# A change to a kernel

A Trainium2 kernel in raw Bass. Each change is traced through the code before it is run; then its result is given, and at the end why.

## The inputs

From the reference program:

~~~python
kernel_name = 'mk_vit_tower_postln_d1_tok_img768_r4_eac02f'
~~~

The reference program's inputs, by name, type and shape:

~~~text
x: float32 [16, 96, 96, 3]
L0_tok_W: float32 [768, 192]
L0_tok_b: float32 [192]
L0_attn_w_qkv: float32 [2304, 192]
L0_attn_w_out: float32 [192, 768]
L0_attn_b_out: float32 [192]
L0_attn_scale: float32 [12]
L0_ffn_Wr: float32 [192, 8]
L0_ffn_br: float32 [8]
L0_ffn_Wgu: float32 [8, 192, 384]
L0_ffn_bgu: float32 [8, 384]
L0_ffn_Wd: float32 [8, 192, 192]
L0_ffn_bd: float32 [8, 192]
~~~

## The kernel

This version passes the check below. Parts that the changes do not touch are left out, as marked.

~~~python
import math
import concourse.bass as bass
from concourse import mybir
from contextlib import ExitStack
D = 192
DA, DB = 128, 64
PD, NC = 768, 6
B, SEQ = 16, 36
T = B * SEQ
TH = T // 2
H, DH = 12, 64
NP = H // 2
E, FI = 8, 192
NPAIR = E // 2
NT = 3 * NPAIR
# ... lines 16 to 29 left out
ALPHA, LIMIT = 1.702, 7.0
GLU_LIMIT = LIMIT / (1.0 + math.exp(-ALPHA * LIMIT))
MASKED = -2.0 ** 126
C_TOKB, C_BOUT, C_SCALE, C_BR, C_BGU, C_IOTA, C_WR, C_BD = 0, 2, 4, 10, 18, 42, 50, 66
C_SMALL = C_BD + D
TS = [324, 252]
TO = [0, 324]
TM = max(TS)
ZN = [3, 2]
ZS = [TS[a] // ZN[a] for a in range(2)]
# ... lines 40 to 47 left out
def vit_layer(nc, xw_in, w_qkv_a, w_qkv_b, w_out, w_gu_a, w_gu_b, w_down, small, out):
# ... lines 49 to 53 left out
    with ctx:
        def sb(name, shape, dt=f32):
            return ctx.enter_context(nc.sbuf_tensor(name, shape, dt))
        def sem(name):
            return ctx.enter_context(nc.semaphore(name))
        def f(ap):
            return ap.bitcast(f32)
# ... lines 61 to 71 left out
        V = reg_x[:, 0:NG * PD].rearrange("p (g n) -> p g n", g=NG)
        reg_q = sb("reg_q", [128, 2 * NP * T])
        qk = reg_q[:, :].rearrange("p (m n) -> p m n", m=2 * NP)
        glu = reg_q[:, 0:4 * TM].rearrange("p (s n) -> p s n", s=4)
        upw = reg_q[:, 4 * TM:8 * TM].rearrange("p (s n) -> p s n", s=4)
        zT = reg_q[:, 3456:3456 + 2 * TM].rearrange("p (k n) -> p k n", k=2)
        res = reg_q[:, 4224:4224 + 5 * D].rearrange("p (j n) -> p j n", j=5)
        zs = reg_q[:, 5376:5376 + 3 * D].rearrange("p (j n) -> p j n", j=3)
# ... lines 80 to 86 left out
        wout = sb("wout", [128, NP, D])
        sm = sb("sm", [128, C_SMALL])
        hT = sb("hT", [128, 3, T], f32r)
        hb = sb("hb", [128, 2, T])
        rnorm = sb("rnorm", [128, 2, T])
        oT = sb("oT", [128, 2, NP, GRP])
        mask_lf = rnorm[:, 0, 0:GRP]
        mask_rf = rnorm[:, 1, 0:HB * GRP]
        reg_h = sb("reg_h", [128, 2 * (D + DB)])
        h1 = reg_h[:, :].rearrange("p (a n) -> p a n", a=2)
        filler = reg_h[:, 0:BANK // 2].bitcast(bf16)
        w2T = sb("w2T", [128, T], f32r)
        rows2 = sb("rows2", [128, 2 * E])
        rows1 = sb("rows1", [128, E])
        zstats = sb("zstats", [128, 3, 6])
        zmv = sb("zmv", [128, 2, 3, 2])
        zvar = sb("zvar", [128, 2, 3])
        zrstd = sb("zrstd", [128, 2, 3])
        znb = sb("znb", [128, 3])
        znb1 = sb("znb1", [128, 1])
        ident = sb("ident", [128, 128])
        fold = sb("fold", [128, 128])
# ... lines 109 to 116 stand in the diff
        bup1 = sb("bup1", [128, NT])
        tbo = sb("tbo", [128, 2])
        small_eps = sb("small_eps", [128, 1])
        warm = sb("warm", [128, 1])
        half = sb("half", [128, 1])
        euler = sb("euler", [128, 1])
        mx_r = sb("mx_r", [128, 2, 6], f32r)
        psum_e = sb("psum_e", [128, 2, 6])
        rinv = sb("rinv", [128, 2, 6])
        stats = sb("stats", [128, 6])
        mv = sb("mv", [128, 2])
        var_e = sb("var_e", [128, 1])
        rstd = sb("rstd", [128, 1])
        lg = sb("lg", [128, 8])
# ... lines 131 to 134 left out
        far = sb("far", [128, 2, 8])
        p2 = sb("p2", [128, 2])
        w2 = sb("w2", [128, 3, 128])
        ps = ctx.enter_context(nc.psum_tensor("ps", [128, 8, BANK], f32))
# ... lines 139 to 144 left out
        def o_tiles(g):
# ... lines 146 to 148 left out
            return qk[:, NP:2 * NP, o:o + SIZES[g]]
        def o_stationary(i, m):
            if i < LATE:
                return oT[:, i % 2, m, 0:TSIZES[i]]
            o = TOFFS[i] - TOFFS[LATE]
            return qk[:, NP + m, o:o + TSIZES[i]]
        W_BATCH = [(0, 1, 2), (3, 4)]
# ... lines 156 to 158 left out
        (s_small, s_wo, s_out, s_rows, s_onehot, s_rawa, s_lgb, s_smlo, s_xb, s_w1hi, s_w1lo) = [
            sem(n) for n in ("s_small", "s_wo", "s_out", "s_rows", "s_onehot", "s_rawa", "s_lgb", "s_smlo", "s_xb", "s_w1hi", "s_w1lo")]
        (s_filler, s_fill, s_sel, s_const, s_smprep, s_smhi, s_xhi, s_xlo, s_whi, s_wlod, s_wlop, s_tok, s_hthi, s_htlo, s_hb,
         s_qk, s_sq, s_raw, s_ssq, s_ssk, s_fold, s_root, s_eps0, s_rec0, s_r0, s_nln, s_r, s_v, s_vev, s_qn, s_kn0, s_kn,
         s_s, s_mx, s_sub, s_e, s_sum, s_rinv, s_p, s_pt, s_ptev, s_pv, s_oev, s_op,
         s_st, s_mv, s_ve, s_rstd, s_h1, s_ht, s_h1hi, s_h1lo, s_lgm, s_lg, s_top, s_gap, s_ti, s_idx, s_egap,
         s_rs, s_p1, s_far, s_p2, s_w2, s_wt, s_w2hi, s_w2lo,
         s_gm, s_um, s_bm, s_glu, s_u, s_b, s_act, s_ahi, s_alo, s_alod, s_dn, s_z, s_zd, s_zt, s_zs,
         s_zst, s_zmv, s_zve, s_zrstd, s_znb, s_zr1, s_znb1, s_res) = [
            sem(n) for n in (
                "s_filler s_fill s_sel s_const s_smprep s_smhi s_xhi s_xlo s_whi s_wlod s_wlop s_tok s_hthi s_htlo s_hb "
                "s_qk s_sq s_raw s_ssq s_ssk s_fold s_root s_eps0 s_rec0 s_r0 s_nln s_r s_v s_vev s_qn s_kn0 s_kn "
                "s_s s_mx s_sub s_e s_sum s_rinv s_p s_pt s_ptev s_pv s_oev s_op "
                "s_st s_mv s_ve s_rstd s_h1 s_ht s_h1hi s_h1lo s_lgm s_lg s_top s_gap s_ti s_idx s_egap "
                "s_rs s_p1 s_far s_p2 s_w2 s_wt s_w2hi s_w2lo "
                "s_gm s_um s_bm s_glu s_u s_b s_act s_ahi s_alo s_alod s_dn s_z s_zd s_zt s_zs "
# ... lines 175 to 204 left out
        def slot_read(use):
            n = uses.index(use)
            if n < 4:
                return None
            kind, j = uses[n - 4]
            if kind == "qk" and j < NP:
                return (s_ssq, j) if j else (s_sq, 1)
            if kind == "qk" and j in ACT_RAW:
                return s_rawa, j - ACT_RAW[0] + 1
            if kind == "qk" and j > ACT_RAW[-1]:
                return s_raw, j + 1 - len(ACT_RAW)
            return {"qk": s_raw, "sum": s_root, "v": s_vev}[kind], j + 1
        def s_bank(u):
            return 2 * (u % 2)
        O_BANK = 6
        L_BANK, HT_COL, LG_COL = 7, 0, 480
        ACC = 4
        B_BANK = O_BANK
        def lg_col(g):
            return LG_COL + 16 * (g == NTT - 1)
        def ht_bank(g):
            return O_BANK if g < 2 else L_BANK
        def wt_bank(b):
            return (O_BANK, L_BANK)[b]
        def place(n):
            return n if n < Z0_AT else n + 1
        Z0_AT = NT + 4
        def e_bank(n):
            return 2 * (place(n) % 2)
        Z_BANK0 = 2 * (Z0_AT % 2)
        Z_BANKS1 = (2, 3)
        def z_place(a, i):
            return (Z_BANK0 + i // 2, D * (i % 2)) if a == 0 else (Z_BANKS1[i], 0)
        block = ctx.enter_context(nc.Block())
        @block.sync
        def _(sp):
# ... lines 241 to 244 left out
            sp.dma_start(sm[:, :], small).then_inc(s_small, 16)
            for k in range(len(pieces)):
# ... lines 247 to 250 left out
                if k == 5:
                    sp.dma_start(wout[:, :, :], w_out).then_inc(s_wo, 16)
            for a in range(2):
                for i in range(ZN[a]):
                    sp.wait_ge(*((s_res, i + 1) if a == 0 else (s_res1[i], 1)))
                    o = TO[a] + ZS[a] * i
# ... lines 257 to 259 left out
        def _(pool):
            nc.gpsimd.memset(filler, 0.0).then_inc(s_filler, 1)
            for t, value in ((ident[:, :], 0.0), (fold[:, :], 0.0), (mask_lf, 0.0),
                             (half[:, :], -0.5), (euler[:, :], math.e), (w2[:, :, :], 0.0), (mask_rf, MASKED)):
# ... lines 264 to 269 left out
            nc.gpsimd.affine_select(out=ident[:, :], in_=ident[:, :], compare_op=ALU.not_equal, fill=1.0, base=0,
# ... lines 271 to 278 left out
            def w_lo_full(k):
# ... lines 280 to 283 left out
                nc.gpsimd.tensor_tensor(wd[:, c:c + 4, 256:384], raw[:, :, 0:DA], f(wd[:, c:c + 4, 0:DA]),
                                        ALU.subtract).then_inc(s_wlop, 1)
            def w_lo_tail(k):
                c = 4 * P_WD.index(k)
                raw = raw_piece(k).rearrange("p (c n) -> p c n", c=4)
                nc.gpsimd.tensor_tensor(wd[:, c:c + 4, 192:256], raw[:, :, DA:D], f(wd[:, c:c + 4, 128:192]),
                                        ALU.subtract).then_inc(s_wlop, 1)
            def w_lo(k):
# ... lines 292 to 297 left out
                else:
                    dst = piece_dst(k)
                    if k >= 8:
                        pool.wait_ge(s_v, NG)
                    nc.gpsimd.tensor_tensor(dst[:, 1, :], raw, f(dst[:, 0, :]), ALU.subtract).then_inc(s_wlop, 1)
            def add_square(m):
                pool.wait_ge(s_sq, m + 1)
                if m > 7:
                    pool.wait_ge(s_ssk, m - 7)
                nc.gpsimd.tensor_tensor(ss[:, 1], ss[:, 1], sq[:, m % 3], ALU.add).then_inc(s_ssk, 1)
            pool.wait_ge(s_sel, 7)
            nc.gpsimd.tensor_copy(ident_r[:, :], ident[:, :])
            nc.gpsimd.tensor_tensor(rows2[:, :], ident[:, 0:2 * E], ident[:, 32:32 + 2 * E], ALU.add).then_inc(s_rows, 1)
            nc.gpsimd.tensor_copy(mask_l[:, :], mask_lf)
            nc.gpsimd.tensor_copy(mask_r[:, :], mask_rf).then_inc(s_const, 1)
            pool.wait_ge(s_rows, 1)
# ... lines 314 to 322 stand in the diff
                add_square(m)
            def k_norm(g):
                n, o = SIZES[g], OFFS[g]
                kk = qk[:, NP:2 * NP, o:o + n]
                if g == 1:
                    pool.wait_ge(s_r, 2)
                    pool.wait_ge(s_raw, 12 - len(ACT_RAW))
                    pool.wait_ge(s_rawa, len(ACT_RAW))
                nc.gpsimd.tensor_tensor(kk, kk, rnorm[:, 1:2, o:o + n].to_broadcast([128, NP, n]),
                                        ALU.mult).then_inc(s_kn, 1)
            def probs(u):
                n = SIZES[u // 2]
                pool.wait_ge(s_rinv, u + 1)
                pp = probabilities(u)[0:n, 0:6 * n].rearrange("p (h j) -> p h j", h=6)
                nc.gpsimd.tensor_tensor(pp, pp, rinv[0:n, u % 2, :].unsqueeze(2).to_broadcast([n, 6, n]),
                                        ALU.mult).then_inc(s_p, 1)
# ... lines 339 to 349 left out
            def z_root():
                pool.wait_ge(s_zve, 1)
                nc.gpsimd.tensor_tensor(zrstd[0:ZS[0], 0, :], zvar[0:ZS[0], 0, :], half[0:ZS[0], :].to_broadcast([ZS[0], 3]),
                                        ALU.pow).then_inc(s_zrstd, 1)
            def act_lo(n):
                pool.wait_ge(s_ahi, n + 1)
                w = TS[n // NT]
                nc.gpsimd.tensor_tensor(acts[:, n % NACT, 1, 0:w], act_f[:, n % 4, 0:w], f(acts[:, n % NACT, 0, 0:w]),
                                        ALU.subtract).then_inc(s_alo, 1)
# ... lines 359 to 399 left out
        def _(act):
            def x_hi(c):
                act.wait_ge(s_x[c], 16)
                nc.scalar.activation(xw[:, c, 0, :], xs[:, c, :], ACT.Copy).then_inc(s_xhi, 1)
            def w_hi(k):
                act.wait_ge(*arrival(k))
                raw = raw_piece(k)
                if k in P_WD:
                    c = 4 * P_WD.index(k)
                    dst = wd[:, c:c + 4, 0:D]
                    raw = raw.rearrange("p (c n) -> p c n", c=4)
                else:
                    dst = piece_dst(k)[:, 0, :]
                    if k >= 8:
                        act.wait_ge(s_v, NG)
                nc.scalar.activation(dst, raw, ACT.Copy).then_inc(s_whi, 1)
            for c in range(NAT, NC):
                x_hi(c)
# ... lines 418 to 424 stand in the diff
                act.wait_ge(s_tok, t + 1)
                nc.scalar.activation(two(hT[:, t]), halves(4 + 2 * t), ACT.Identity,
                                     bias=sm[:, C_TOKB + t:C_TOKB + t + 1]).then_inc(s_hthi, 1)
            nc.scalar.activation(piece_dst(1)[:, 0, 256:PD], raw_piece(1)[:, 256:PD], ACT.Copy).then_inc(s_whi, 1)
            def h_bias(t):
                act.wait_ge(s_htlo, t + 1)
                act.wait_ge(s_smprep, 3)
                nc.scalar.activation(two(hb[:, t]), halves(4 + 2 * t), ACT.Identity,
                                     bias=tbo[:, t:t + 1]).then_inc(s_hb, 1)
            h_bias(0)
            h_bias(1)
            def square(m):
                if m < NP:
                    act.wait_ge(s_raw, m + 1)
# ... lines 439 to 442 left out
                if m % NP == 0:
                    dst = two(ss[:, m // NP])
                else:
                    dst = halves(slot["qk", m]) if m < NP else two(sq[:, m % 3])
                nc.scalar.activation(dst, halves(slot["qk", m]), ACT.Square).then_inc(s_sq, 1)
            def raw(m):
                nc.scalar.activation(two(qk[:, m]), halves(slot["qk", m]), ACT.Copy).then_inc(s_rawa, 1)
# ... lines 450 to 462 left out
            def v_evac(g):
# ... lines 464 to 467 left out
                nc.scalar.activation(V[0:n, g].rearrange("p (a n) -> p a n", a=2),
                                     ps[0:n, slot["v", g]:slot["v", g] + 2, 0:PD // 2], ACT.Copy).then_inc(s_vev, 1)
# ... lines 470 to 476 left out
            nc.scalar.activation(warm[:, :], sm[:, C_SCALE:C_SCALE + 1], ACT.Sqrt)
# ... lines 478 to 504 left out
            def pt_evac(u):
# ... lines 506 to 509 left out
                nc.scalar.activation(PT[0:n, u % 2, 0:6 * n].rearrange("p (b n) -> p b n", b=2),
                                     ps[0:n, 4:6, 0:HB * n], ACT.Copy).then_inc(s_ptev, 1)
            def o_evac(u):
                g, j = divmod(u, 2)
                n = SIZES[g]
                act.wait_ge(s_pv, u + 1)
                if g == 2:
                    act.wait_ge(s_op, 1)
                nc.scalar.activation(o_tiles(g)[:, 3 * j:3 * j + 3, :],
                                     ps[:, O_BANK, 0:HB * n].rearrange("p (m n) -> p m n", m=3), ACT.Copy)\
                    .then_inc(s_oev, 1)
            def h1_evac(g):
                n, o = TSIZES[g], TOFFS[g]
                act.wait_ge(s_ht, g + 1)
                nc.scalar.activation(h1T[:, 0:2, o:o + n],
                                     ps[:, ht_bank(g), HT_COL:HT_COL + 2 * n].rearrange("p (k n) -> p k n", k=2),
                                     ACT.Copy).then_inc(s_h1hi, 1)
            def choose(g):
                n = TSIZES[g]
                iota = sm[0:n, C_IOTA:C_IOTA + 8]
                act.wait_ge(s_ti, g + 1)
                if g >= 1:
                    act.wait_ge(s_w2, 2 * g)
                nc.scalar.activation(rt[0:n, 0:2], top_i[0:n, 0:2], ACT.Copy).then_inc(s_idx, 1)
                act.wait_ge(s_idx, g + 1)
                for j in range(2):
                    nc.scalar.activation(far[0:n, j, :], iota, ACT.Abs, bias=rt[0:n, j:j + 1], scale=-1.0)\
                        .then_inc(s_far, 1)
                act.wait_ge(s_p1, g + 1)
                nc.scalar.activation(p2[0:n, :], rt[0:n, 4:6], ACT.Copy, scale=rt[0:n, 3:4]).then_inc(s_p2, 1)
                act.wait_ge(s_far, 2 * g + 2)
                act.wait_ge(s_p2, g + 1)
# ... lines 542 to 549 stand in the diff
                o, n = TOFFS[first], TOFFS[last] + TSIZES[last] - TOFFS[first]
                act.wait_ge(s_wt, last + 1)
                nc.scalar.activation(w2T[:, o:o + n], ps[:, wt_bank(b), 0:n], ACT.Copy).then_inc(s_w2hi, 1)
            def expert(n):
                c = n % NT
                cg = C_BGU + 6 * (c // 3) + c % 3
                act.wait_ge(s_gm, n + 1)
                if n >= 4:
                    act.wait_ge(s_act, n - 3)
                w = TS[n // NT]
                nc.scalar.activation(glu[:, n % 4, 0:w], ps[:, e_bank(n), 0:w], ACT.Gelu_apprx_sigmoid,
                                     bias=sm[:, cg:cg + 1]).then_inc(s_glu, 1)
            def act_hi(n):
                act.wait_ge(s_act, n + 1)
                if n >= NACT:
                    act.wait_ge(s_dn, n - NACT + 1)
                w = TS[n // NT]
                nc.scalar.activation(acts[:, n % NACT, 0, 0:w], act_f[:, n % 4, 0:w], ACT.Copy).then_inc(s_ahi, 1)
# ... lines 568 to 572 left out
            def z_copy(a):
# ... lines 574 to 576 left out
                nc.scalar.activation(zT[:, 0, 0:TS[a]], ps[:, ACC, 0:TS[a]], ACT.Copy).then_inc(s_z, 1)
            def z_evac():
                act.wait_ge(s_zt, 1)
                nc.scalar.activation(zs[0:ZS[0], 0:2, :], ps[0:ZS[0], Z_BANK0, 0:2 * D].rearrange("p (i n) -> p i n", i=2),
                                     ACT.Copy).then_inc(s_zs, 1)
                nc.scalar.activation(zs[0:ZS[0], 2, :], ps[0:ZS[0], Z_BANK0 + 1, 0:D], ACT.Copy).then_inc(s_zs, 1)
            def z_scale_first():
                act.wait_ge(s_znb1, 1)
                nc.scalar.activation(res[0:ZS[1], 3, :], ps[0:ZS[1], Z_BANKS1[0], 0:D], ACT.Identity, bias=znb1[0:ZS[1], :],
# ... lines 586 to 662 left out
        def _(dve):
            def x_lo(c):
                dve.wait_ge(s_x[c], 16)
                dve.wait_ge(s_xhi, c - NAT + 1)
                nc.vector.tensor_tensor(xw[:, c, 1, :], xs[:, c, :], f(xw[:, c, 0, :]), ALU.subtract).then_inc(s_xlo, 1)
            def w_lo(k):
# ... lines 669 to 671 left out
                nc.vector.tensor_tensor(dst[:, 1, :], raw_piece(k), f(dst[:, 0, :]), ALU.subtract).then_inc(s_wlod, 1)
# ... lines 673 to 677 left out
            nc.vector.reciprocal(inv_scale[:, :], sm[:, C_SCALE:C_SCALE + NP]).then_inc(s_smprep, 1)
            nc.vector.tensor_scalar_add(bup1[:, :], sm[:, C_BGU:C_BGU + 2 * NT].rearrange(
                "p (s u k) -> p s u k", s=NPAIR, u=2)[:, :, 1], 1.0).then_inc(s_smprep, 1)
            nc.vector.tensor_tensor(tbo[:, :], sm[:, C_TOKB:C_TOKB + 2], sm[:, C_BOUT:C_BOUT + 2],
# ... lines 682 to 684 left out
            nc.vector.tensor_tensor(piece_dst(1)[:, 1, 0:256], raw_piece(1)[:, 0:256], f(piece_dst(1)[:, 0, 0:256]),
                                    ALU.subtract).then_inc(s_w1lo, 1)
            up = slice(64, 128)
            dve.wait_ge(s_hthi, 1)
            nc.vector.scalar_tensor_tensor(out=two(hT[:, 2]), in0=halves(4), scalar=sm[:, C_TOKB:C_TOKB + 1],
                                           in1=two(f(hT[:, 0])), op0=ALU.add, op1=ALU.subtract).then_inc(s_htlo, 1)
            dve.wait_ge(s_hthi, 2)
            nc.vector.scalar_tensor_tensor(out=two(hT[up, 1]), in0=ps[up, 6:8, 0:TH],
                                           scalar=sm[up, C_TOKB + 1:C_TOKB + 2], in1=two(f(hT[up, 1])),
                                           op0=ALU.add, op1=ALU.subtract).then_inc(s_htlo, 1)
            dve.wait_ge(s_whi, 2)
            nc.vector.tensor_tensor(piece_dst(1)[:, 1, 256:PD], raw_piece(1)[:, 256:PD], f(piece_dst(1)[:, 0, 256:PD]),
                                    ALU.subtract).then_inc(s_wlod, 1)
            def raw(m):
                if m < NP:
                    dve.wait_ge(s_qk, m + 1)
                    nc.vector.tensor_scalar(two(qk[:, m]), halves(slot["qk", m]), inv_scale[:, m:m + 1], None,
                                            ALU.mult).then_inc(s_raw, 1)
# ... lines 703 to 718 left out
            def q_norm(g):
                n, o = SIZES[g], OFFS[g]
                qq = qk[:, 0:NP, o:o + n]
                if g == 0:
                    dve.wait_ge(s_r0, 1)
                    dve.wait_ge(s_raw, NP)
                elif g == 1:
                    dve.wait_ge(s_r, 1)
                nc.vector.tensor_tensor(qq, qq, rnorm[:, 0:1, o:o + n].to_broadcast([128, NP, n]),
                                        ALU.mult).then_inc(s_qn, 1)
# ... lines 729 to 734 left out
            def first_k():
                kk = qk[:, NP:2 * NP, 0:GRP]
# ... lines 737 to 739 left out
                nc.vector.tensor_tensor(kk, kk, rnorm[:, 1:2, 0:GRP].to_broadcast([128, NP, GRP]),
                                        ALU.mult).then_inc(s_kn0, 1)
            dve.wait_ge(s_smprep, 3)
            raw(0)
            for m in range(1, 12):
                if m not in ACT_RAW:
                    raw(m)
                if 2 <= m <= NP:
# ... lines 748 to 782 left out
            def ln1_stats(g):
                n = TSIZES[g]
                dve.wait_ge(s_op, g + 1)
                if g >= 1:
                    dve.wait_ge(s_h1, 2 * g)
                statistics(g, ps[0:n, L_BANK, 0:D], s_st, s_mv, s_ve)
            def ln1(g):
# ... lines 790 to 793 left out
                nc.vector.tensor_scalar(h1[0:n, g % 2, 0:D], ps[0:n, L_BANK, 0:D], mv[0:n, 0:1], rstd[0:n, 0:1],
                                        ALU.subtract, ALU.mult).then_inc(s_h1, 1)
                nc.vector.tensor_scalar(h1[0:n, g % 2, D:D + DB], ps[0:n, L_BANK, DA:D], mv[0:n, 0:1], rstd[0:n, 0:1],
                                        ALU.subtract, ALU.mult).then_inc(s_h1, 1)
            def h1_lo(g):
                n, o = TSIZES[g], TOFFS[g]
                dve.wait_ge(s_h1hi, g + 1)
                nc.vector.tensor_tensor(h1T[:, 2, o:o + n], ps[:, ht_bank(g), HT_COL:HT_COL + n], f(h1T[:, 0, o:o + n]),
                                        ALU.subtract).then_inc(s_h1lo, 1)
                nc.vector.tensor_tensor(h1T[up, 1, o:o + n], ps[up, ht_bank(g), HT_COL + n:HT_COL + 2 * n],
                                        f(h1T[up, 1, o:o + n]), ALU.subtract).then_inc(s_h1lo, 1)
            def read_logits(g):
# ... lines 806 to 810 left out
                nc.vector.tensor_tensor(lgb[0:n, :], ps[0:n, ht_bank(g), c + 8:c + 16], sm[0:n, C_BR:C_BR + 8],
# ... lines 812 to 815 left out
            def rank(g):
# ... lines 817 to 822 left out
                nc.vector.tensor_scalar(rt[0:n, 2:3], top[0:n, 1:2], top[0:n, 0:1], None, ALU.subtract)\
                    .then_inc(s_gap, 1)
                nc.vector.max_index(top_i[0:n, :], top[0:n, :], lg[0:n, :]).then_inc(s_ti, 1)
            def router_weights(g):
# ... lines 827 to 829 left out
                nc.vector.tensor_scalar(rt[0:n, 7:8], rt[0:n, 3:4], -1.0, -1.0, ALU.mult, ALU.add).then_inc(s_rs, 1)
                dve.wait_ge(s_rs, 2 * g + 2)
                nc.vector.reciprocal(rt[0:n, 4:6], rt[0:n, 6:8]).then_inc(s_p1, 1)
            def w2_lo(b):
                first, last = W_BATCH[b][0], W_BATCH[b][-1]
                o, n = TOFFS[first], TOFFS[last] + TSIZES[last] - TOFFS[first]
                dve.wait_ge(s_w2hi, b + 1)
                nc.vector.tensor_tensor(w2T[32:48, o:o + n], ps[32:48, wt_bank(b), 0:n],
                                        f(w2T[32:48, o:o + n]), ALU.subtract).then_inc(s_w2lo, 1)
            def up_in(n):
                c = n % NT
                dve.wait_ge(s_um, n + 1)
                if n >= 4:
                    dve.wait_ge(s_act, n - 3)
                w = TS[n // NT]
                nc.vector.tensor_scalar(upw[:, n % 4, 0:w], ps[:, e_bank(n) + 1, 0:w], bup1[:, c:c + 1], LIMIT + 1,
                                        ALU.add, ALU.min).then_inc(s_u, 1)
            def weigh(n):
                dve.wait_ge(s_bm, n + 1)
                dve.wait_ge(s_u, n + 1)
                w = TS[n // NT]
                nc.vector.scalar_tensor_tensor(out=upw[:, n % 4, 0:w], in0=upw[:, n % 4, 0:w], scalar=1.0 - LIMIT,
                                               in1=ps[:, B_BANK, 0:w], op0=ALU.max, op1=ALU.mult).then_inc(s_b, 1)
            def expert_in(n):
                up_in(n)
                weigh(n)
                expert_act(n)
            def expert_act(n):
                dve.wait_ge(s_glu, n + 1)
                dve.wait_ge(s_b, n + 1)
                if n >= 4:
                    dve.wait_ge(s_alo, min(n - 3, LAST_LO))
                w = TS[n // NT]
                nc.vector.scalar_tensor_tensor(out=act_f[:, n % 4, 0:w], in0=glu[:, n % 4, 0:w], scalar=GLU_LIMIT,
                                               in1=upw[:, n % 4, 0:w], op0=ALU.min, op1=ALU.mult).then_inc(s_act, 1)
            def act_lo(n):
                dve.wait_ge(s_ahi, n + 1)
                w = TS[n // NT]
                nc.vector.tensor_tensor(acts[:, n % NACT, 1, 0:w], act_f[:, n % 4, 0:w], f(acts[:, n % NACT, 0, 0:w]),
                                        ALU.subtract).then_inc(s_alod, 1)
            def z_tail(a):
# ... lines 871 to 873 left out
                nc.vector.tensor_copy(zT[:, 1, 0:TS[a]], ps[:, ACC + 1, 0:TS[a]]).then_inc(s_zd, 1)
            def z_tile(a, i):
                if a == 0:
                    return zs[0:ZS[0], i, :]
                return ps[0:ZS[1], Z_BANKS1[i], 0:D]
# ... lines 879 to 896 left out
            def ln2_bias_first():
                dve.wait_ge(s_zr1, 1)
                nc.vector.scalar_tensor_tensor(out=znb1[0:ZS[1], :], in0=zmv[0:ZS[1], 1, 0, 0:1], scalar=-1.0,
                                               in1=zrstd[0:ZS[1], 1, 0:1], op0=ALU.mult, op1=ALU.mult).then_inc(s_znb1, 1)
            def ln2_scale(i):
                dve.wait_ge(s_zr1, i + 1)
                nc.vector.tensor_scalar(res[0:ZS[1], 3 + i, :], z_tile(1, i), zmv[0:ZS[1], 1, i, 0:1],
                                        zrstd[0:ZS[1], 1, i:i + 1], ALU.subtract, ALU.mult).then_inc(s_res1[i], 1)
# ... lines 905 to 931 left out
            nc.vector.tensor_copy(onehot[:, :].rearrange("p (e n) -> p e n", e=E),
                                  rows1[:, :].unsqueeze(2).to_broadcast([128, E, 128])).then_inc(s_onehot, 1)
# ... lines 934 to 971 left out
            for n in range(9, 2 * NT):
# ... lines 973 to 991 left out
                if n == NT + 10:
                    dve.wait_ge(s_zrstd, 1)
                    nc.vector.scalar_tensor_tensor(out=znb[0:ZS[0], :], in0=zmv[0:ZS[0], 0, :, 0], scalar=-1.0,
                                                   in1=zrstd[0:ZS[0], 0, :], op0=ALU.mult, op1=ALU.mult).then_inc(s_znb, 1)
# ... lines 996 to 1006 left out
        def _(pe):
            mm = nc.tensor.matmul
            def keep_warm(n):
                for _ in range(n):
                    mm(ps[:, 3, :], filler[:, 0:128], filler, start=True, stop=True)
            pe.wait_ge(s_filler, 1)
            keep_warm(6)
            for c in range(NAT):
                pe.wait_ge(s_x[c], 16)
                for a in range(2):
                    if c == 0 and a == 1:
                        pe.wait_ge(s_xb, 16)
                    for t in range(2):
                        mm(ps[:, 4 + 2 * t + a, 0:TH], xs[:, c, 128 * t:128 * t + 128],
                           xs[:, c, WX + TH * a:WX + TH * a + TH], start=(c == 0), stop=False)
            for c in range(NAT, NC):
                hi, lo = xw[:, c, 0], xw[:, c, 1]
                pe.wait_ge(s_xhi, c - NAT + 1)
                for t in range(2):
                    for a in range(2):
                        mm(ps[:, 4 + 2 * t + a, 0:TH], hi[:, 128 * t:128 * t + 128],
                           hi[:, WX + TH * a:WX + TH * a + TH], start=False, stop=False)
                pe.wait_ge(s_xlo, c - NAT + 1)
                for t in range(2):
                    for wx, px in ((hi, lo), (lo, hi)):
                        for a in range(2):
                            last = mm(ps[:, 4 + 2 * t + a, 0:TH], wx[:, 128 * t:128 * t + 128],
                                      px[:, WX + TH * a:WX + TH * a + TH], start=False,
                                      stop=(c == NC - 1 and wx is lo))
                    if c == NC - 1:
                        last.then_inc(s_tok, 1)
            def wide(bank, w_a, w_b, x, o, n):
                cols = slice(o, o + n)
                out_ap = ps[:, bank, 0:n]
                mm(out_ap, w_a(0), x[:, 0, cols], start=True, stop=False)
                mm(out_ap, w_a(1), x[:, 0, cols], start=False, stop=False)
                mm(out_ap, w_a(0), x[:, 2, cols], start=False, stop=False)
                mm(out_ap, w_b(0), x[:, 1, cols], start=False, stop=False)
                return mm(out_ap, w_b(1), x[:, 1, cols], start=False, stop=True)
            def first_units():
                wa, wb = wqkv[:, 0, 0], wqkv[:, 0, 1]
                def step(w, x, start=False):
                    for m in range(2):
                        for a in range(2):
                            mm(ps[:, slot["qk", m] + a, 0:TH], w[:, 128 * m:128 * m + 128],
# ... lines 1052 to 1054 left out
                step(wa[:, 0], hT[:, 0], start=True)
                pe.wait_ge(s_wlod, 1)
                step(wa[:, 1], hT[:, 0])
                pe.wait_ge(s_htlo, 1)
                step(wa[:, 0], hT[:, 2])
                pe.wait_ge(s_w1lo, 1)
                pe.wait_ge(s_htlo, 2)
                for m in range(2):
                    for k in range(2):
                        for a in range(2):
                            last = mm(ps[:, slot["qk", m] + a, 0:TH], wb[:, k, 128 * m:128 * m + 128],
                                      hT[:, 1, TH * a:TH * a + TH], start=False, stop=(k == 1))
                    last.then_inc(s_qk, 1)
            def qk_unit(m):
# ... lines 1069 to 1075 stand in the diff
                if m in (2, 3):
                    pe.wait_ge(s_hb, m - 1)
                if slot_read(("qk", m)):
                    pe.wait_ge(*slot_read(("qk", m)))
                for a in range(2):
                    last = wide(slot["qk", m] + a, lambda k: wqkv[:, s, 0, k, cols],
                                lambda k: wqkv[:, s, 1, k, cols], hT, TH * a, TH)
                last.then_inc(s_qk, 1)
            def norm_sum(t):
                pe.wait_ge(s_sel, 7)
                pe.wait_ge(s_ssk if t else s_ssq, 5)
                pe.wait_ge(*slot_read(("sum", t)))
                for a in range(2):
                    last = mm(ps[:, slot["sum", t] + a, 0:TH], fold[:, :], ss[:, t, TH * a:TH * a + TH],
                              start=True, stop=True)
                last.then_inc(s_fold, 1)
            def v_proj(g, sides=(0, 1)):
# ... lines 1093 to 1097 left out
                tok = slice(o, o + n)
                for a in sides:
                    cols = slice(PD // 2 * a, PD // 2 * (a + 1))
                    out_ap = ps[0:n, slot["v", g] + a, 0:PD // 2]
                    mm(out_ap, hT[:, 0, tok], wqkv[:, 2, 0, 0, cols], start=True, stop=False)
                    mm(out_ap, hT[:, 0, tok], wqkv[:, 2, 0, 1, cols], start=False, stop=False)
                    mm(out_ap, hT[:, 2, tok], wqkv[:, 2, 0, 0, cols], start=False, stop=False)
                    mm(out_ap, hT[:, 1, tok], wqkv[:, 2, 1, 0, cols], start=False, stop=False)
                    last = mm(out_ap, hT[:, 1, tok], wqkv[:, 2, 1, 1, cols], start=False, stop=True)
                if 1 in sides:
                    last.then_inc(s_v, 1)
# ... lines 1109 to 1120 left out
            def scores(u):
                g, j = divmod(u, 2)
# ... lines 1123 to 1131 left out
                for i in range(2):
                    r = slice(64 * i, 64 * i + 64)
                    mm(ps[0:n, b + i, 0:HB * n], mask_l[r, 0:n],
                       mask_r[r, :].rearrange("p (h j) -> p h j", h=HB)[:, :, 0:n], start=True, stop=False,
                       skip_group_check=True)
# ... lines 1137 to 1141 left out
                for m in range(3):
                    for i in range(2):
                        r = slice(64 * i, 64 * i + 64)
                        last = mm(ps[0:n, b + i, m * n:(m + 1) * n], qk[r, 3 * j + m, o:o + n],
                                  qk[r, NP + 3 * j + m, o:o + n], start=False, stop=(i == 0 and m == 2),
                                  skip_group_check=True)
                last.then_inc(s_s, 1)
            def subtract_max(u):
# ... lines 1150 to 1152 left out
                mm(ps[0:n, b + 1, 0:HB * n], ident_r[0:n, 0:n],
                   mx_r[0:n, u % 2, HB:2 * HB].unsqueeze(2).to_broadcast([n, HB, n]),
                   start=False, stop=True, skip_group_check=True).then_inc(s_sub, 1)
            def p_transpose(u):
# ... lines 1157 to 1162 left out
                for i in range(2):
                    for m in range(3):
                        last = nc.tensor.transpose(ps[0:n, 4 + i, m * n:(m + 1) * n],
                                                   probabilities(u)[0:n, (3 * i + m) * n:(3 * i + m + 1) * n], ident[0:n, 0:n])
                last.then_inc(s_pt, 1)
            def weighted(u):
                g, j = divmod(u, 2)
# ... lines 1170 to 1179 left out
                for m in range(3):
                    for i in range(2):
                        c = 128 * (3 * j + m) + 64 * i
                        last = mm(ps[64 * i:64 * i + 64, O_BANK, m * n:(m + 1) * n], V[0:n, g, c:c + 64],
                                  PT[0:n, u % 2, (3 * i + m) * n:(3 * i + m + 1) * n], start=True, stop=True)
                last.then_inc(s_pv, 1)
            def project(g):
                n, o = TSIZES[g], TOFFS[g]
                pe.wait_ge(s_oev, (2, 4, 6, 10, 12)[g])
                if g == 0:
                    pe.wait_ge(s_wo, 16)
                    pe.wait_ge(s_hb, 2)
                else:
                    pe.wait_ge(s_h1, 2 * g)
                if g == 3:
                    pe.wait_ge(s_lg, 3)
# ... lines 1196 to 1207 stand in the diff
                    pe.wait_ge(s_oev, 2 * g + 4)
                pe.wait_ge(s_h1, 2 * g + 2)
                nc.tensor.transpose(ps[:, ht_bank(g), HT_COL:HT_COL + n], h1[0:n, g % 2, 0:DA], ident[0:n, 0:n])
                nc.tensor.transpose(ps[:, ht_bank(g), HT_COL + n:HT_COL + 2 * n], h1[0:n, g % 2, DA:D + DB],
                                    ident[0:n, 0:n]).then_inc(s_ht, 1)
            def logits(g):
                n, o = TSIZES[g], TOFFS[g]
                tok = slice(o, o + n)
                pe.wait_ge(s_h1lo, 2 * (g + 1) if g < LATE else 2 * NTT)
                if g < 2:
                    pe.wait_ge(s_oev, 2 * g + 5)
                out_ap = ps[0:n, ht_bank(g), lg_col(g):lg_col(g) + 16]
                both = out_ap.rearrange("p (k e) -> p k e", k=2)
                mm(both, h1T[:, 0, tok], wr[:, :, 0:8], start=True, stop=False, skip_group_check=True)
                mm(out_ap[:, 0:8], h1T[:, 2, tok], wr[:, 0, 0:8], start=False, stop=False, skip_group_check=True)
                mm(both, h1T[:, 1, tok], wr[:, :, 8:16], start=False, stop=True,
                   skip_group_check=True).then_inc(s_lgm, 1)
            def w_transpose(b):
# ... lines 1226 to 1229 left out
                for g in W_BATCH[b]:
                    n, c = TSIZES[g], TOFFS[g] - TOFFS[W_BATCH[b][0]]
                    pe.wait_ge(s_w2, 2 * g + 2)
                    nc.tensor.transpose(ps[:, wt_bank(b), c:c + n], w2[0:n, g % 3, :], ident[0:n, 0:n])\
                        .then_inc(s_wt, 1)
            def gate_up(n, parts=(0, 1)):
                a, c = divmod(n, NT)
                s, k = divmod(c, 3)
                b = e_bank(n)
                if n < 2 and 0 in parts:
# ... lines 1240 to 1242 left out
                    pe.wait_ge(s_h1lo, 2 * NTT)
                if a == 0 and k == 0 and 0 in parts:
                    pe.wait_ge(*lo_done(P_GU[s][1]))
                back = [q for q in range(2 * NT) if place(q) == place(n) - 2]
                if place(n) - 2 == Z0_AT:
                    pe.wait_ge(s_zs, 2)
                for u in parts:
                    if back:
                        pe.wait_ge((s_glu, s_u)[u], back[0] + 1)
                    part = slice(384 * u + 128 * k, 384 * u + 128 * k + 128)
                    last = wide(b + u, lambda j: wgu[:, gu_place(s), 0, j, part],
                                lambda j: wgu[:, gu_place(s), 1, j, part], h1T, TO[a], TS[a])
                    last.then_inc((s_gm, s_um)[u], 1)
            def spread(n):
                a, c = divmod(n, NT)
                s, k = divmod(c, 3)
                if n == 0:
                    pe.wait_ge(s_onehot, 1)
                    pe.wait_ge(s_oev, NU)
                    pe.wait_ge(s_w2lo, 1)
                else:
                    pe.wait_ge(s_b, n)
                if n == NT:
                    pe.wait_ge(s_w2lo, 2)
                first = 256 * s + (0, 128, 64)[k]
                mm(ps[:, B_BANK, 0:TS[a]], onehot[:, first:first + 128], w2T[:, TO[a]:TO[a] + TS[a]], start=True, stop=True)\
                    .then_inc(s_bm, 1)
            def expert(n):
                gate_up(n)
                spread(n)
            def residual(a):
                if a == 0:
                    pe.wait_ge(s_ptev, NU)
                    pe.wait_ge(s_w2lo, 1)
                else:
                    pe.wait_ge(s_w2lo, 2)
                    pe.wait_ge(s_z, 1)
                    pe.wait_ge(s_zd, 1)
                w = TS[a]
                cols = slice(TO[a], TO[a] + w)
# ... lines 1283 to 1291 stand in the diff
                    pe.wait_ge(*lo_done(P_WD[c // 4]))
                pe.wait_ge(s_ahi, n + 1)
                w = TS[a]
                hi, lo = acts[:, n % NACT, 0, 0:w], acts[:, n % NACT, 1, 0:w]
                end = c == NT - 1
                mm(ps[:, ACC, 0:w], wd[:, c, 0:DA], hi, start=False, stop=False, skip_group_check=True)
                mm(ps[:, ACC, 0:w], wd[:, c, 256:384], hi, start=False, stop=False, skip_group_check=True)
                mm(ps[:, ACC + 1, 0:w], wd[:, c, 128:256], hi, start=False, stop=False, skip_group_check=True)
                pe.wait_ge(*((s_alo, n + 1) if n < LAST_LO else (s_alod, n + 1 - LAST_LO)))
                mm(ps[:, ACC, 0:w], wd[:, c, 0:DA], lo, start=False, stop=end, skip_group_check=True)
                mm(ps[0:64, ACC + 1, 0:w], wd[:, c, 128:192], lo, start=False, stop=end, skip_group_check=True)\
                    .then_inc(s_dn, 1)
            def z_tiles(a):
                pe.wait_ge(s_z, a + 1)
# ... lines 1306 to 1313 left out
                for i in range(ZN[a]):
                    b, o = z_place(a, i)
                    tok = slice(n * i, n * i + n)
                    nc.tensor.transpose(ps[0:n, b, o:o + DA], zT[:, 0, tok], ident[:, :])
                    last = mm(ps[0:n, b, o + DA:o + D], zT[:, 1, tok], fold[:, 0:DB], start=True, stop=True)
                    if a == 1 or i == 2:
                        last.then_inc(s_zt, 1)
# ... lines 1321 to 1402 left out
def kernel(x, L0_tok_W, L0_tok_b, L0_attn_w_qkv, L0_attn_w_out, L0_attn_b_out, L0_attn_scale, L0_ffn_Wr, L0_ffn_br,
# ... lines 1404 to 1411 left out
    w_tok = arr(L0_tok_W).reshape(NC, 128, D)
    xw = np.concatenate([w_tok, w_tok[:, :, DA:], xT], axis=2)
    wqkvT = arr(L0_attn_w_qkv).T.reshape(D, 3, PD).transpose(1, 0, 2)
    w_outT = arr(L0_attn_w_out).T.reshape(NC, 128, D).transpose(1, 0, 2)
    def tiles(a):
        lead = a.shape[0]
        a = a.reshape(lead, NPAIR, 2, 2, FI)
        full = a[..., :DA].transpose(0, 1, 3, 2, 4).reshape(lead, NPAIR, 2, 2 * DA)
        rest = a[..., DA:].transpose(0, 1, 3, 2, 4).reshape(lead, NPAIR, 2, 2 * DB)
        return np.concatenate([full, rest], axis=3).reshape(lead, NPAIR, 6 * 128)
    w_gu = tiles(arr(L0_ffn_Wgu).transpose(1, 0, 2).reshape(D, E * 2 * FI)).transpose(1, 0, 2)
    b_gu = tiles(arr(L0_ffn_bgu).reshape(1, E * 2 * FI)).reshape(NPAIR * 6, 128).T
    wd = arr(L0_ffn_Wd).reshape(NPAIR, 2, FI, D)
    wd = np.concatenate([wd[:, :, :DA].reshape(NPAIR, 2 * DA, D), wd[:, :, DA:].reshape(NPAIR, 2 * DB, D)], axis=1)
    wd = wd.reshape(3, 4, 128, D).transpose(0, 2, 1, 3).reshape(3, 128, 4 * D)
    small = np.zeros((128, C_SMALL), np.float32)
    for col, vec in ((C_TOKB, arr(L0_tok_b)), (C_BOUT, arr(L0_attn_b_out))):
        small[:, col] = vec[:DA]
        small[:DB, col + 1] = small[DB:, col + 1] = vec[DA:]
    small[:, C_SCALE:C_SCALE + NP] = np.repeat(arr(L0_attn_scale).reshape(NP, 2).T, DH, axis=0)
    small[:, C_BR:C_BR + E] = arr(L0_ffn_br)
    small[:, C_BGU:C_BGU + 2 * NT] = b_gu
# ... lines 1434 to 1440 stand in the diff
    nc = bacc.Bacc("TRN2", target_bir_lowering=False, num_devices=1)
    arrays, aps = {}, []
    for name, a in ins.items():
        arrays[name] = np.ascontiguousarray(a)
        aps.append(nc.dram_tensor(name, a.shape, mybir.dt.float32, kind="ExternalInput").ap())
    out = nc.dram_tensor("out", (T, D), mybir.dt.float32, kind="ExternalOutput").ap()
    vit_layer(nc, *aps, out)
    r = run_bass_kernel_spmd(nc, [arrays], core_ids=[0])
    return r.results[0]["out"].reshape(B, SEQ, D)
~~~

## The check

Each version is built for the chip and then run in the instruction-level simulator with its race detector on. The run must end, and the outputs must be finite and agree with the reference within bounds. A version can fail by a data race, a semaphore race, a deadlock, NaN or inf, wrong values, a read of memory that it has not written, or a refusal by the build. The simulator fills memory that was never written with NaN and refuses most reads of bytes that still belong to an earlier tile.

## Change 1, to the kernel above

~~~diff
--- before.py
+++ after.py
@@ -109,8 +109,7 @@
         ident_r = sb("ident_r", [128, 128], f32r)
         onehot = sb("onehot", [128, E * 128], f32r)
         wr = sb("wr", [128, 2, 16], f32r)
-        bd = sb("bd", [128, 2 * D], f32r)
-        bd_hi, bd_tail, bd_lo = bd[:, 0:DA], bd[:, DA:2 * DA], bd[:, 2 * DA:]
+        bd = sb("bd", [128, D], f32r)
         mask_l = sb("mask_l", [128, GRP], bf16)
         mask_r = sb("mask_r", [128, HB * GRP], bf16)
         inv_scale = sb("inv_scale", [128, NP])
@@ -314,9 +313,11 @@
             nc.gpsimd.tensor_tensor(rows1[:, :], rows2[:, 0:E], rows2[:, E:2 * E], ALU.add).then_inc(s_rows, 1)
             pool.wait_ge(s_smhi, 2)
             nc.gpsimd.tensor_tensor(wr[:, 1], sm[:, C_WR:C_BD], f(wr[:, 0]), ALU.subtract).then_inc(s_smlo, 1)
-            nc.gpsimd.tensor_tensor(bd_lo, sm[:, C_BD:C_BD + DA], f(bd_hi), ALU.subtract).then_inc(s_smlo, 1)
-            nc.gpsimd.tensor_tensor(bd_tail[:, DB:2 * DB], sm[:, C_BD + DA:C_SMALL], f(bd_tail[:, 0:DB]), ALU.subtract)\
+            lo_rows = slice(64, 96)
+            pool.wait_ge(s_smlo, 1)
+            nc.gpsimd.tensor_tensor(bd[lo_rows, :], sm[lo_rows, C_BD:C_SMALL], f(bd[lo_rows, :]), ALU.subtract)\
                 .then_inc(s_smlo, 1)
+            pool.wait_ge(s_smlo, 2)
             for k in range(2, 6):
                 w_lo(k)
             for m in range(7, 10):
@@ -418,7 +419,7 @@
             w_hi(0)
             act.wait_ge(s_small, 16)
             nc.scalar.activation(wr[:, 0], sm[:, C_WR:C_BD], ACT.Copy).then_inc(s_smhi, 1)
-            nc.scalar.activation(bd[:, 0:D], sm[:, C_BD:C_SMALL], ACT.Copy).then_inc(s_smhi, 1)
+            nc.scalar.activation(bd[:, :], sm[:, C_BD:C_SMALL], ACT.Copy).then_inc(s_smhi, 1)
             act.wait_ge(*arrival(1))
             nc.scalar.activation(piece_dst(1)[:, 0, 0:256], raw_piece(1)[:, 0:256], ACT.Copy).then_inc(s_w1hi, 1)
             for t in range(2):
@@ -542,8 +543,8 @@
                 if g >= 3:
                     act.wait_ge(s_wt, g - 2)
                 for j, prob in enumerate((rt[0:n, 4:6], p2[0:n, :])):
-                    nc.scalar.activation(w2[0:n, g % 3, 0:64].rearrange("p (a e) -> p a e", a=2)[:, :, 8 * j:8 * j + 8],
-                                         far[0:n, j:j + 1, :].to_broadcast([n, 2, 8]), ACT.Relu,
+                    nc.scalar.activation(w2[0:n, g % 3, 0:96].rearrange("p (a e) -> p a e", a=3)[:, :, 8 * j:8 * j + 8],
+                                         far[0:n, j:j + 1, :].to_broadcast([n, 3, 8]), ACT.Relu,
                                          bias=prob[:, 0:1], scale=prob[:, 1:2]).then_inc(s_w2, 1)
             def w2_hi(b):
                 first, last = W_BATCH[b][0], W_BATCH[b][-1]
@@ -1069,7 +1070,7 @@
                 s, p = divmod(m, NP)
                 cols = slice(128 * p, 128 * p + 128)
                 if m == NP:
-                    pe.wait_ge(s_smlo, 3)
+                    pe.wait_ge(s_smlo, 2)
                     pe.wait_ge(*lo_done(3))
                 if m == 2:
                     pe.wait_ge(s_wlod, 2)
@@ -1196,12 +1197,13 @@
                 if g == 4:
                     pe.wait_ge(s_h1lo, 8)
                 tok = slice(o, o + n)
+                for t in range(2):
+                    mm(ps[0:n, L_BANK, DA * t:DA * t + DA], hb[:, t, tok], ident[:, :], start=(t == 0), stop=False,
+                       is_transpose=True, skip_group_check=True)
                 for m in range(NP):
-                    mm(ps[0:n, L_BANK, 0:D], o_stationary(g, m), wout[:, m, :], start=(m == 0), stop=False,
-                       skip_group_check=True)
-                mm(ps[0:n, L_BANK, 0:DA], hb[:, 0, tok], ident[:, :], start=False, stop=False, skip_group_check=True)
-                mm(ps[0:n, L_BANK, DA:D], hb[:, 1, tok], ident[:, 0:DB], start=False, stop=True,
-                   skip_group_check=True).then_inc(s_op, 1)
+                    last = mm(ps[0:n, L_BANK, 0:D], o_stationary(g, m), wout[:, m, :], start=False, stop=(m == NP - 1),
+                              skip_group_check=True)
+                last.then_inc(s_op, 1)
             def h1_transpose(g):
                 n = TSIZES[g]
                 if g < 2:
@@ -1283,9 +1285,8 @@
                 mm(ps[:, ACC, 0:w], ident_r[:, :], h1T[:, 0, cols], start=True, stop=False, skip_group_check=True)
                 mm(ps[:, ACC, 0:w], ident_r[:, :], h1T[:, 2, cols], start=False, stop=False, skip_group_check=True)
                 mm(ps[:, ACC + 1, 0:w], ident_r[:, :], h1T[:, 1, cols], start=True, stop=False, skip_group_check=True)
-                for part in (bd_hi, bd_lo):
-                    mm(ps[:, ACC, 0:w], part, w2T[:, cols], start=False, stop=False, skip_group_check=True)
-                mm(ps[:, ACC + 1, 0:w], bd_tail, w2T[:, cols], start=False, stop=False, skip_group_check=True)
+                mm(ps[:, ACC, 0:w], bd[:, 0:DA], w2T[:, cols], start=False, stop=False, skip_group_check=True)
+                mm(ps[0:64, ACC + 1, 0:w], bd[:, DA:D], w2T[:, cols], start=False, stop=False, skip_group_check=True)
             def down(n):
                 a, c = divmod(n, NT)
                 if a == 0 and c % 4 == 0:
@@ -1434,7 +1435,7 @@
     small[:, C_IOTA:C_IOTA + E] = np.arange(E)
     small[:, C_WR:C_WR + E] = arr(L0_ffn_Wr)[:DA]
     small[:DB, C_WR + E:C_WR + 2 * E] = small[DB:, C_WR + E:C_WR + 2 * E] = arr(L0_ffn_Wr)[DA:]
-    for row in (0, E, 32, 32 + E):
+    for row in (0, E, 32, 32 + E, 64, 64 + E):
         small[row:row + E, C_BD:C_BD + D] = arr(L0_ffn_bd)
     ins = {"xw_in": xw, "w_qkv_a": wqkvT[:, :DA], "w_qkv_b": wqkvT[:, DA:], "w_out": w_outT,
            "w_gu_a": w_gu[:, :DA], "w_gu_b": w_gu[:, DA:], "w_down": wd, "small": small}
~~~

### Trace

1. Hunks, in diff order.
- `bd` shrinks from [128, 384] to [128, 192] f32r, and the names `bd_hi`, `bd_tail`, `bd_lo` go away.
- Pool: two low-part subtractions become one in-place subtraction on partitions 64..95 of `bd`, with self-waits on `s_smlo` at 1 and 2.
- ACT: the copy into `bd` now covers `bd[:, :]`, still 192 columns.
- ACT `choose`: the `w2` write covers three 32-column groups instead of two.
- PE `qk_unit`: the wait on `s_smlo` drops from 3 to 2.
- PE `project`: two transposing matmuls of `hb` open the group in `L_BANK` (bank 7), columns 0..255. Six matmuls follow with `start=False`.
- PE `residual`: three bias matmuls become two, into banks ACC=4 and 5, the second on partitions 0..63.
- Host: `small` gains `bd` copies at rows 64..71 and 72..79.

2. Does the `s_smlo` count still meet its waits? The increments are `wr[:, 1]` to 1 and the `bd` subtraction to 2. Pool waits for 1 before the second instruction, after the first was issued, so that wait can be met. It then waits for 2, also met. PE at `m == NP` waits for 2, which is the final total. No printed wait remains at 3. Only one increment is in flight at a time, so each value has one meaning.

3. Who writes `bd` before each read? ACT writes all 192 columns on 128 partitions and raises `s_smhi` to 2. Pool waits `s_smhi` 2 and then rewrites rows 64..95. PE reads `bd` in `residual`, long after `m == NP` waited for `s_smlo` 2. That wait covers Pool's write directly and ACT's through Pool. The in-place operand has identical input and output addresses, each element in its own partition, so no other core's partition is read. All operands are in SBUF, on 32 partitions starting at 64, which suits GpSimd. `sm[lo_rows, C_BD:C_SMALL]` is 192 wide, as is `bd[lo_rows, :]`.

4. What values does `bd` hold? Rows 0..15 and 32..47 hold the rounded bias. Rows 64..79 hold bias minus rounded bias. Rows 80..95 are 0 - 0 and the other rows copy zeros, since `small` starts from `np.zeros`. `C_BD:C_SMALL` is D columns wide, so the host rows fill it. The host rows at 64 touch only columns from C_BD on, so `wr`'s source is untouched.

5. What does `w2` hold now? `w2[0:n, g % 3, 0:96]` viewed with a=3 has 32-column groups. For j=0 columns 0..7, 32..39, 64..71 are written; for j=1 columns 8..15, 40..47, 72..79. The input broadcast is [n, 3, 8], matching the output. `s_w2` still rises twice per g, so waits at `2 * g + 2` stand. Slot reuse still goes through `s_wt, g - 2` for g >= 3: g=3 waits for transpose 0 and g=4 for transpose 1. The remaining columns were zeroed by the `w2` memset.

6. After the transpose, `w2_hi` copies all 128 rows to `w2T` and `w2_lo` rewrites rows 32..47 only. So rows 0..15 are w_hi, rows 32..47 w_lo, rows 64..79 w_hi. Against `bd` this gives w_hi·b_hi + w_lo·b_hi + w_hi·b_lo. The only term lost is the old w_lo·b_lo, which is second order.

7. Does the new block 64..79 disturb `spread`, which multiplies all of `w2T` by `onehot`? `rows2` is `ident[:, 0:16] + ident[:, 32:48]`. `rows1` adds its two halves, so column e is nonzero at partitions e, 8+e, 32+e and 40+e only. Partitions 64..79 have zero rows in `onehot`. The weights are finite, so zero times them adds nothing. The gate weights are unchanged.

8. `residual`: the first matmul takes 128 stationary columns into bank 4. The second takes `bd[:, 128:192]`, 64 columns, into `ps[0:64, 5]`. The earlier `ident_r` matmul on bank 5 used `start=True` over 128 partitions, which set the bits on all four quadrants, so the half-height matmul adds. Formerly partitions 64..127 received the low tail, which `fold[:, 0:DB]` later added in. Now the low tail arrives on partitions 0..63 through rows 64..79. The sum across the fold is the same, and no double count appears. Both operands are f32r.

9. `project`, shapes. The stationary operand `hb[:, t, tok]` is [128, n] and the moving operand `ident[:, :]` is [128, 128], so the output is [n, 128]. t=0 goes to columns 0..127 and t=1 to 128..255. All are fp32, the same form as the transpose of `zT[:, 0, tok]` with `ident[:, :]`. The bank has 512 columns. `hb[:, 1]` is written on all partitions by `h_bias` from weights whose tail is doubled, so columns 192..255 receive finite duplicates. `ln1` reads only 0..191.

10. Do the six `start=False` matmuls really add? The PSUM page of the Trainium skill says that 1- and 2-byte transposes never accumulate and leave bits oddly, but that an fp32 transpose did set its bits. Here t=0 with `start=True` clears the bank and sets columns 0..127. t=1 with `start=False` finds columns 128..255 clear, overwrites them and sets them. Then m=0..5 add onto set bits over 0..191 and stop at m=5. The result is hb plus the projection. The stale value from the previous g cannot survive, since each g clears first. The same page states that matmuls complete in program order, so `last` at m=5 covers the group.

11. Do the added columns 192..255 hit something live? `logits` uses columns 480 and up. For g < 2 `ht_bank` is bank 6. For g=2 `h1_transpose` fills bank 7 columns up to 2n, at most 256. `project(3)` waits `s_lg` 3, and logits(2) had waited `s_h1lo` 6, whose DVE step had waited `s_h1hi`. So both readers are finished. `project(4)` waits `s_h1lo` 8, the end of the readers of g=3. `ln1` of g-1 is covered by `s_h1` at 2g. Before g=0, QKV-stage readers of bank 7 took columns from 0 across half of T or half of PD, so the ordering that protected columns 0..191 came from the same instructions.

12. Inputs of the moved instructions: `hb` now comes first in the group, but `pe.wait_ge(s_hb, 2)` and `s_wo` stand before the whole group at g=0. `ident` was finished before `norm_sum`'s `s_sel` 7 on PE. Later `h1_transpose` and `logits` are unchanged.

13. Can the builder refuse `is_transpose=True` through `mm` with `stop=False`? Input and output are both fp32, matching the rule that transposes write the input dtype. No printed rule forbids the flags; the Trainium skill does not say more. This leaves a small risk.

14. Weighing: counts, rows, bits and readers all close. The riskiest new access is the accumulation onto the transposed `hb` in bank 7. It closes by `start=(t == 0)` together with the fp32 transpose setting its bits. The forecast is a pass.

Verdict before the run: it passes the check (chance of passing: 87 in 100).

### Result

The version passed the check. It also gave the right result on a Trainium2 chip.

## Why change 1 passed

A near version failed with a data race:

~~~text
RaceCondition: Serialization hazard (Pool instruction with Q7 core 4 reading SBUF partitions 64-79 then Pool instruction with Q7 core 0 reading SBUF partitions 64-79): the earlier instruction is Pool instruction #26 and engine Pool is only synchronized with Pool instructions through #22 when the current instruction issues; two Q7 cores both reading, or both writing, the same 16 SBUF partitions at the same time can corrupt data and hang the Pool engine (seen on trn2 hardware). Make the Pool engine wait for the earlier instruction's completion before it issues the current one.
Earlier instruction:
[cut]
~~~

From that version to this one (the hunks that bear on the fault; 5 others are left out):

~~~diff
--- before.py
+++ after.py
@@ -318,6 +315,8 @@
             nc.gpsimd.tensor_tensor(wr[:, 1], sm[:, C_WR:C_BD], f(wr[:, 0]), ALU.subtract).then_inc(s_smlo, 1)
             lo_rows = slice(64, 96)
+            pool.wait_ge(s_smlo, 1)
             nc.gpsimd.tensor_tensor(bd[lo_rows, :], sm[lo_rows, C_BD:C_SMALL], f(bd[lo_rows, :]), ALU.subtract)\
                 .then_inc(s_smlo, 1)
+            pool.wait_ge(s_smlo, 2)
             for k in range(2, 6):
                 w_lo(k)
~~~

The easiest place to break is Pool's instruction on `lo_rows = slice(64, 96)`. The message shows the Q7 cores counted from the operand's start partition, so core 0 serves partitions 64-79 there. The `wr[:, 1]` subtraction before it starts at partition 0, so core 4 serves 64-79. Both read SBUF on those partitions: the first reads `sm` and `wr[:, 0]`, the second `sm` and `bd`. The GPSIMD page of the Trainium skill says consecutive Pool instructions are no barrier between cores. The message adds the deciding rule: two cores reading the same 16 partitions at once can corrupt data and hang Pool, even without a data dependence.

`pool.wait_ge(s_smlo, 1)` orders the full-height subtraction before the shifted one. `pool.wait_ge(s_smlo, 2)` orders the shifted one before the following full-height work, `w_lo(k)`. The near version lacks exactly these two waits, and its message reports core 4 then core 0 on partitions 64-79, with Pool synchronized only through #22 when #26 is the earlier instruction. The pair is the `wr[:, 1]` subtraction and the `bd[lo_rows, :]` subtraction: that order of cores matches the first missing wait, and the numbers fit, since `pool.wait_ge(s_rows, 1)` covers Pool through the `rows2` addition and the `wr[:, 1]` subtraction is the fourth Pool compute instruction after it. The near version's 5 other hunks are not printed, so what they change cannot be read here; the message names only the two Pool instructions.

The trace in hindsight. The forecast was right, but the decisive hazard was not reached. Step 2 checked the two waits only as counts that can be met, not for what they protect.
Step 3 is false: "so no other core's partition is read". With start partition 64, core 0 serves 64-79 and core 1 serves 80-95; these were served by cores 4 and 5 in the preceding start-0 instruction.
Step 14 is false in ranking bank 7 as "The riskiest new access"; the near version's failure is in the Pool pair.
Step 11 rests on left-out lines for the QKV-stage readers of bank 7 and for `LATE`. The result settles the doubt in step 13 about the flags, and the chip run supports the accumulation of step 10.

To carry over. When a change adds a Pool compute instruction whose operand starts at a nonzero partition, map its Q7 cores from that start and check for a completion wait both before it and after it against neighbouring Pool instructions on the same partitions, even if they only read in common.
